# A change to a kernel

A Trainium2 kernel in Tile for eight cores. Each change is traced through the code before it is run; then its result is given, and at the end why.

## The inputs

From the reference program:

~~~python
kernel_name = 'mk_conv_preact_d2_conv_nchw512_9f81dd'
~~~

The reference program's inputs, by name, type and shape, before any split over the cores:

~~~text
x: bfloat16 [8, 512, 64, 64]
L0_conv_Wq: bfloat16 [512, 512]
L0_conv_bq: bfloat16 [512]
L0_conv_Wk: bfloat16 [512, 512]
L0_conv_bk: bfloat16 [512]
L0_conv_Wv: bfloat16 [512, 512]
L0_conv_bv: bfloat16 [512]
L1_conv_norm_g: bfloat16 [512]
L1_conv_norm_b: bfloat16 [512]
L1_conv_in_proj_w: bfloat16 [512, 128]
L1_conv_conv_w: bfloat16 [256, 4]
L1_conv_conv_b: bfloat16 [256]
L1_conv_x_proj_w: bfloat16 [40, 256]
L1_conv_dt_proj_w: bfloat16 [256, 8]
L1_conv_dt_proj_b: bfloat16 [256]
L1_conv_A_log: bfloat16 [256, 16]
L1_conv_D_param: bfloat16 [256]
L1_conv_out_proj_w: bfloat16 [128, 256]
L1_conv_proj_w: bfloat16 [512, 512]
L1_conv_proj_b: bfloat16 [512]
L1_conv_skip_scale: bfloat16 [1]
~~~

## The kernel

This version passes the check below. Parts that the changes do not touch are left out, as marked.

~~~python
from contextlib import ExitStack
import concourse.bass as bass
import concourse.tile as tile
from concourse import mybir
from concourse.libnrt import PhysicalAddress, get_dma_mask_from_physical
from concourse.replica_groups import logical_to_physical_core_id
F = mybir.ActivationFunctionType
ALU = mybir.AluOpType
AX = mybir.AxisListType
f32 = mybir.dt.float32
bf = mybir.dt.bfloat16
ET = mybir.EngineType
N_CORES = 8
C = 512
NC4 = 4
L = 4096
TM = 1024
TB = [512, 1024, 1024, 1024, 512]
NBLK = len(TB)
T0 = [sum(TB[:i]) for i in range(NBLK)]
DH = 2
S = 16
GROUPS = [list(range(N_CORES))]
def input_shard_spec():
    return {"x": (("core_a", "core_b", "hbm"), None, None, None)}
def kernel(tc: tile.TileContext, ins: dict, outs: list) -> None:
    nc = tc.nc
    out = outs[0]
    with ExitStack() as ctx:
        ctx.enter_context(nc.allow_low_precision(reason="bf16 operands, fp32 accumulation"))
        ctx.enter_context(nc.allow_non_contiguous_dma(reason="small parameter columns"))
        _body(nc, tc, ins, out, ctx)
def _body(nc, tc, ins, out, ctx):
    const = ctx.enter_context(tc.tile_pool(name="const", bufs=1))
    dram = ctx.enter_context(tc.tile_pool(name="dram", bufs=1, space=bass.MemoryType.DRAM))
    psm = ctx.enter_context(tc.tile_pool(name="psm", bufs=2, space=bass.MemoryType.PSUM))
    every = [
        dram.tile([N_CORES, 128, NC4 * TB[b]], bf, name=f"every{b}", tag=f"every{b}") for b in range(NBLK)
# ... lines 39 to 43 left out
    def P1(shape, dt, name):
        return const.tile(shape, dt, name=name, tag=name)
    def misc():
        return psm.tile([128, 512], f32, name="m", tag="m")
    x_sb = P1([128, NC4, L], bf, "x_sb")
# ... lines 49 to 53 left out
    prs = pro.enter_context(tc.tile_pool(name="pro", bufs=1))
    prp = pro.enter_context(tc.tile_pool(name="prp", bufs=1, space=bass.MemoryType.PSUM))
    def Q(shape, dt, name):
        return prs.tile(shape, dt, name=name, tag=name)
    wq = Q([128, 4, 512], bf, "wq")
    wk = Q([128, 4, 512], bf, "wk")
    wv = Q([128, 4, 512], bf, "wv")
    pw = Q([128, 4, 512], bf, "pw")
    ipw = Q([128, 4, 128], bf, "ipw")
    for t_, k_ in ((wq, "L0_conv_Wq"), (wk, "L0_conv_Wk"), (wv, "L0_conv_Wv")):
        nc.scalar.dma_start(out=t_[:], in_=ins[k_].rearrange("(n p) k -> p n k", p=128))
    bq_b = P1([128, 4], bf, "bq_b")
    nc.sync.dma_start(out=bq_b[:], in_=ins["L0_conv_bq"].rearrange("(n p) -> p n", p=128))
    nc.scalar.dma_start(out=ipw[:], in_=ins["L1_conv_in_proj_w"].rearrange("(n p) k -> p n k", p=128))
    xpw = Q([40, 256], bf, "xpw")
    nc.scalar.dma_start(out=xpw[:], in_=ins["L1_conv_x_proj_w"][:, :])
    dpw = Q([128, 2, 8], bf, "dpw")
    nc.scalar.dma_start(out=dpw[:], in_=ins["L1_conv_dt_proj_w"].rearrange("(n p) k -> p n k", p=128))
    opw = Q([128, 256], bf, "opw")
    nc.scalar.dma_start(out=opw[:], in_=ins["L1_conv_out_proj_w"][:, :])
    nc.scalar.dma_start(out=pw[:], in_=ins["L1_conv_proj_w"].rearrange("(n p) k -> p n k", p=128))
    ident = P1([128, 128], bf, "ident")
    nc.gpsimd.memset(ident[:], 0.0)
    nc.gpsimd.affine_select(
        out=ident[:], in_=ident[:], compare_op=ALU.not_equal, fill=1.0,
        base=0, pattern=[[-1, 128]], channel_multiplier=1,
    )
    grp = P1([128, 128], f32, "grp")
    nc.gpsimd.memset(grp[:], 1.0 / (16.0 * L))
    g3 = grp[:].rearrange("p (a b) -> p a b", b=16)
    nc.gpsimd.affine_select(
        out=g3, in_=g3, compare_op=ALU.is_ge, fill=0.0,
        base=0, pattern=[[-16, 8], [0, 16]], channel_multiplier=1,
# ... lines 87 to 89 left out
        base=15, pattern=[[16, 8], [0, 16]], channel_multiplier=-1,
    )
    ones_c = P1([128, 128], bf, "ones_c")
    nc.vector.memset(ones_c[:], 1.0 / C)
    dummy = P1([128, 1], f32, "dummy")
    nc.vector.memset(dummy[:], 1.0)
    ztile = Q([128, 1024], bf, "ztile")
    nc.gpsimd.memset(ztile[:], 0.0)
    def col(name, n, src):
        raw = P1([128, n], bf, name + "_r")
        nc.sync.dma_start(out=raw[:], in_=src.rearrange("(n p) -> p n", p=128))
        o = P1([128, n], f32, name)
        return o, raw
    cols = {}
    for nm, n, k_ in (
        ("bv16", 4, "L0_conv_bv"), ("norm_g", 4, "L1_conv_norm_g"), ("norm_b", 4, "L1_conv_norm_b"),
        ("conv_b", 2, "L1_conv_conv_b"), ("dt_b", 2, "L1_conv_dt_proj_b"), ("dparam", 2, "L1_conv_D_param"),
        ("proj_b", 4, "L1_conv_proj_b"),
    ):
        cols[nm] = col(nm, n, ins[k_])
    conv_wr = P1([128, 2, 4], bf, "conv_wr")
    nc.sync.dma_start(out=conv_wr[:], in_=ins["L1_conv_conv_w"].rearrange("(n p) k -> p n k", p=128))
    alog = P1([128, 2, S], bf, "alog")
    nc.sync.dma_start(out=alog[:], in_=ins["L1_conv_A_log"].rearrange("(n p) k -> p n k", p=128))
    skip_r = P1([128, 1], bf, "skip_r")
    nc.sync.dma_start(out=skip_r[:], in_=ins["L1_conv_skip_scale"].rearrange("(a b) -> a b", b=1).broadcast_to([128, 1]))
    g_row = Q([128, 512], bf, "g_row")
    nc.sync.dma_start(out=g_row[:], in_=ins["L1_conv_norm_g"].rearrange("(a b) -> a b", a=1).broadcast_to([128, 512]))
    b_row = Q([128, 512], bf, "b_row")
    nc.sync.dma_start(out=b_row[:], in_=ins["L1_conv_norm_b"].rearrange("(a b) -> a b", a=1).broadcast_to([128, 512]))
    dgb = []
    for i in range(2):
        d = dram.tile([4, 128, 128 * S], bf, name=f"dgb{i}", tag=f"dgb{i}")
        for tt in range(4):
            nc.sync.dma_start(
                out=d[tt].rearrange("p (a f) -> p a f", a=2), in_=ztile[:].unsqueeze(1).broadcast_to([128, 2, 1024])
            )
        dgb.append(d)
    norm_g, norm_b, conv_b, dt_b, dparam, proj_b, bv16 = (
        cols[k_][0] for k_ in ("norm_g", "norm_b", "conv_b", "dt_b", "dparam", "proj_b", "bv16")
    )
    conv_w = P1([128, 2, 4], f32, "conv_w")
# ... lines 132 to 135 left out
    w_xi = P1([128, 4, 2, 128], bf, "w_xi")
    w_z = P1([128, 2, 128], bf, "w_z")
    w_xpA = P1([128, 2, 24], bf, "w_xpA")
    w_xpB = P1([128, 2, 16], bf, "w_xpB")
    w_dt = P1([8, 256], bf, "w_dt")
    w_o = P1([128, 2, 128], bf, "w_o")
    w_p = P1([128, 4, 512], bf, "w_p")
    bias_o = P1([128, 4], f32, "bias_o")
# ... lines 144 to 147 left out
    for nm in ("norm_g", "norm_b", "conv_b", "dt_b", "dparam", "proj_b"):
        nc.gpsimd.tensor_copy(cols[nm][0][:], cols[nm][1][:])
    nc.gpsimd.tensor_copy(conv_w[:], conv_wr[:])
    nc.gpsimd.tensor_copy(skip_f[:], skip_r[:])
    wc = Q([128, 4, 2, 128], bf, "wc")
    for k in range(4):
        for h in range(2):
            nc.gpsimd.tensor_scalar(wc[:, k, h], ipw[:, h], conv_w[:, h, k : k + 1], None, ALU.mult)
    nc.gpsimd.tensor_scalar(skI[:], ident[:], skip_f[:, 0:1], None, ALU.mult)
    for h in range(2):
        nc.gpsimd.tensor_scalar(dI[:, h], ident[:], dparam[:, h : h + 1], None, ALU.mult)
    pg = Q([128, 4, 512], bf, "pg")
    jb = Q([128, 4, 512], bf, "jb")
    for oi in range(4):
        nc.gpsimd.tensor_tensor(pg[:, oi], pw[:, oi], g_row[:], ALU.mult)
    for oi in range(4):
        nc.gpsimd.tensor_tensor(jb[:, oi], pw[:, oi], b_row[:], ALU.mult)
    def wtp(dst, src, rows, eng):
        ps = prp.tile([128, 1024], bf, name="wt", tag="wt", bufs=2)
        w = src[0].shape[0]
        for i, s_ in enumerate(src):
            nc.tensor.transpose(ps[:rows, i * w : (i + 1) * w], s_, ident[:w, :w])
        p = ps[:rows, : len(src) * w]
        if eng == "a":
            nc.scalar.copy(dst, p)
        else:
            nc.vector.tensor_copy(dst, p)
    xs16 = Q([128, 4, 256], f32, "xs16")
    st = Q([128, 4, 2], f32, "st")
    sqj = Q([128, L], bf, "sqj")
    xavp = [prp.tile([128, 2, 256], f32, name=f"xav{i}", tag=f"xav{i}", bufs=1) for i in range(2)]
    xsp = prp.tile([128, 2, 256], f32, name="xsp", tag="xsp", bufs=1)
    def xav_mm(c):
        v = x_sb[:, c].rearrange("p (a i w j) -> p a i w j", a=16, i=4, w=16)
        o = xavp[c // 2][:, c % 2].rearrange("p (a w) -> p a w", w=16)
        for i in range(4):
            for j in range(4):
                nc.tensor.matmul(o, ident[:], v[:, :, i, :, j], start=(i == 0 and j == 0), stop=(i == 3 and j == 3))
    def xs_mm(c):
        v = x_sb[:, c].rearrange("p (n k) -> p n k", k=16)
        for k in range(16):
            nc.tensor.matmul(xsp[:, c - 2], ident[:], v[:, :, k], start=(k == 0), stop=(k == 15))
    for c in range(3):
        nc.scalar.activation(sqj[:], x_sb[:, c], F.Square, accum_out=st[:, c, 1:2])
    for c in range(2):
        nc.vector.tensor_reduce(xs16[:, c], x_sb[:, c].rearrange("p (n k) -> p n k", k=16), AX.X, ALU.add)
    nc.vector.tensor_reduce(st[:, 0:2, 0], xs16[:, 0:2], AX.X, ALU.add)
    sqk = Q([128, L], bf, "sqk")
    nc.vector.scalar_tensor_tensor(sqk[:], x_sb[:, 3], 1.0, x_sb[:, 3], ALU.mult, ALU.mult, accum_out=st[:, 3, 1:2])
    xav_mm(0)
    xav_mm(1)
    xav_mm(2)
    xs_mm(2)
    xs_mm(3)
    xav_mm(3)
    for c in (2, 3):
        nc.scalar.activation(xs16[:, c], xsp[:, c - 2], F.Copy, accum_out=st[:, c, 0:1])
    nc.scalar.activation(dummy[:], dummy[:], F.Abs_reciprocal_sqrt)
    def group_norm_coeffs(stats, r, q, nm):
        ps = misc()
        nc.tensor.matmul(ps[:, 0:8], grp[:], stats[:].rearrange("p c k -> p (c k)"), start=True, stop=True)
        mv = Q([128, 4, 2], f32, "mv" + nm)
        nc.vector.tensor_copy(mv[:].rearrange("p c k -> p (c k)"), ps[:, 0:8])
        va = Q([128, 4], f32, "va" + nm)
        nc.vector.tensor_tensor(va[:], mv[:, :, 0], mv[:, :, 0], ALU.mult)
        nc.vector.tensor_tensor(va[:], mv[:, :, 1], va[:], ALU.subtract)
        nc.vector.tensor_scalar(va[:], va[:], 0.0, 1e-5, ALU.max, ALU.add)
        nc.scalar.activation(r[:], va[:], F.Abs_reciprocal_sqrt)
        nc.vector.scalar_tensor_tensor(q[:], mv[:, :, 0], -1.0, r[:], ALU.mult, ALU.mult)
# ... lines 217 to 223 left out
    G = Q([128, 4, 512], bf, "G")
    for ci in range(4):
        ps = misc()
        for oi in range(4):
# ... lines 228 to 230 left out
    ps = misc()
    for ci in range(4):
        for oi in range(4):
# ... lines 234 to 239 left out
    RT = Q([128, 4, 256], bf, "RT")
    for ci in range(4):
        ps = misc()
        for cj in range(4):
            nc.tensor.matmul(ps[:, :256], G[:, cj, ci * 128 : (ci + 1) * 128], xa[:, cj], start=(cj == 0), stop=(cj == 3))
        nc.scalar.activation(RT[:, ci], ps[:, :256], F.Identity, bias=wkb[:, ci : ci + 1])
    for c in range(NC4):
        nc.vector.tensor_scalar(xv[:, c], xs16[:, c], r1[:, c : c + 1], q1b[:, c : c + 1], ALU.mult, ALU.add)
    wvT = Q([128, 4, 512], bf, "wvT")
    for j in range(4):
        wtp(wvT[:, j], [wv[:, i, j * 128 : (j + 1) * 128] for i in range(4)], 128, "v")
    V = Q([128, 2, 512], bf, "V")
    AT = Q([128, 2, 256], bf, "AT")
    Ab = Q([128, 2, 256], bf, "Ab")
    isq = float(C) ** -0.5
    nc.scalar.activation(dummy[:], dummy[:], F.Exp)
    scp, mxs, es, sms = [], [], [], []
    for n in range(2):
        ps = misc()
        for ci in range(4):
            nc.tensor.matmul(ps[:, :256], RT[:, ci, n * 128 : (n + 1) * 128], xa[:, ci], start=(ci == 0), stop=(ci == 3))
        scp.append(ps)
    for n in range(2):
        mx = Q([128, 1], f32, f"mx{n}")
        nc.vector.tensor_reduce(mx[:], scp[n][:, :256], AX.X, ALU.max)
        nc.vector.tensor_scalar(mx[:], mx[:], -isq, None, ALU.mult)
        e = Q([128, 256], f32, f"e{n}")
        sm = Q([128, 1], f32, f"sm{n}")
        nc.scalar.activation(e[:], scp[n][:, :256], F.Exp, bias=mx[:, 0:1], scale=isq, accum_out=sm[:, 0:1])
        es.append(e)
        sms.append(sm)
    for n in range(2):
        nc.vector.reciprocal(sms[n][:], sms[n][:])
        nc.vector.tensor_scalar(Ab[:, n], es[n][:], sms[n][:, 0:1], None, ALU.mult)
    nc.scalar.activation(A_neg[:], alog[:], F.Exp)
    nc.gpsimd.tensor_scalar(A_neg[:], A_neg[:], -1.0, None, ALU.mult)
    nc.scalar.activation(dummy[:], dummy[:], F.Abs_reciprocal_sqrt)
    for m in range(2):
        ps = prp.tile([128, 512], f32, name="wt", tag="wt", bufs=2)
        for ci in range(4):
            nc.tensor.matmul(ps[:], xv[:, ci, m * 128 : (m + 1) * 128], wvT[:, ci], start=(ci == 0), stop=(ci == 3))
        nc.scalar.copy(V[:, m], ps[:])
    for m in range(2):
        wtp(AT[:, m], [Ab[:, n, m * 128 : (m + 1) * 128] for n in range(2)], 128, "v" if m else "a")
    st2 = Q([128, 4, 2], f32, "st2")
    so = Q([128, 4], f32, "so")
    so2 = Q([128, 4], f32, "so2")
    w1 = Q([128, 4, 256], f32, "w1")
    xs2 = Q([128, 4, 256], f32, "xs2")
    nc.vector.tensor_scalar(xs2[:], xs16[:], 2.0, None, ALU.mult)
    for co in range(4):
        ps = misc()
        for m in range(2):
            nc.tensor.matmul(ps[:, :256], V[:, m, co * 128 : (co + 1) * 128], AT[:, m], start=(m == 0), stop=(m == 1))
        nc.scalar.activation(o_bf[:, co], ps[:, :256], F.Identity, bias=bv16[:, co : co + 1], accum_out=so[:, co : co + 1])
        nc.vector.scalar_tensor_tensor(w1[:, co], o_bf[:, co], 16.0, xs2[:, co], ALU.mult, ALU.add)
        nc.vector.scalar_tensor_tensor(w1[:, co], w1[:, co], 1.0, o_bf[:, co], ALU.mult, ALU.mult, accum_out=so2[:, co : co + 1])
    nc.vector.scalar_tensor_tensor(st2[:, :, 0], so[:], 16.0, st[:, :, 0], ALU.mult, ALU.add)
    nc.vector.tensor_tensor(st2[:, :, 1], st[:, :, 1], so2[:], ALU.add)
    for k in range(4):
        wtp(w_xi[:, k].rearrange("p h e -> p (h e)"), [wc[:, k, h] for h in range(2)], 128, "a" if k % 2 else "v")
    group_norm_coeffs(st2, r2, q2, "2")
    wtp(w_z[:].rearrange("p h e -> p (h e)"), [ipw[:, 2 + h] for h in range(2)], 128, "v")
    for h in range(2):
        ps = prp.tile([128, 1024], bf, name="wt", tag="wt", bufs=2)
        nc.tensor.transpose(ps[:, :40], xpw[:, h * 128 : (h + 1) * 128], ident[:40, :40])
        nc.vector.tensor_copy(w_xpA[:, h, 0:8], ps[:, 0:8])
        nc.vector.tensor_copy(w_xpB[:, h], ps[:, 8:24])
        nc.vector.tensor_copy(w_xpA[:, h, 8:24], ps[:, 24:40])
    wtp(w_dt[:], [dpw[:, h] for h in range(2)], 8, "v")
    wtp(w_o[:].rearrange("p h e -> p (h e)"), [opw[:, h * 128 : (h + 1) * 128] for h in range(2)], 128, "v")
    rs = Q([128, 4], f32, "rs")
    bo = Q([128, 4], f32, "bo")
    def late_w():
        nc.vector.tensor_reduce(bo[:], jb[:], AX.X, ALU.add)
        nc.vector.tensor_tensor(bias_o[:], bo[:], proj_b[:], ALU.add)
        nc.vector.tensor_reduce(rs[:], pg[:], AX.X, ALU.add)
        nc.vector.tensor_scalar(rs[:], rs[:], 1.0 / C, None, ALU.mult)
        for oi in range(4):
            nc.vector.tensor_scalar(pg[:, oi], pg[:, oi], rs[:, oi : oi + 1], None, ALU.subtract)
        for j in range(4):
            wtp(w_p[:, j], [pg[:, i, j * 128 : (j + 1) * 128] for i in range(4)], 128, "a")
    late_w()
    pro.close()
    _main(nc, tc, ctx, out, dict(locals()))
def _main(nc, tc, ctx, out, g):
    x_sb, ident, ones_c = g["x_sb"], g["ident"], g["ones_c"]
    norm_g, norm_b, conv_b, dt_b = g["norm_g"], g["norm_b"], g["conv_b"], g["dt_b"]
    A_neg, skI, dI = g["A_neg"], g["skI"], g["dI"]
    w_xi, w_z, w_xpA, w_xpB, w_dt, w_o, w_p = (g[k] for k in ("w_xi", "w_z", "w_xpA", "w_xpB", "w_dt", "w_o", "w_p"))
    bias_o, o_bf, r2, q2, psm, const = (g[k] for k in ("bias_o", "o_bf", "r2", "q2", "psm", "const"))
    every, cc, pid, dgb = g["every"], g["cc"], g["pid"], g["dgb"]
    NK = NBLK * NC4
    UN = DH * S
    NU = NK * UN
    DA_BUFS = 6
    Y_LAG = 3
    CB_AHEAD = 3
    work = ctx.enter_context(tc.tile_pool(name="work", bufs=2))
    psu = ctx.enter_context(tc.tile_pool(name="psu", bufs=2, space=bass.MemoryType.PSUM))
    psy = ctx.enter_context(tc.tile_pool(name="psy", bufs=1, space=bass.MemoryType.PSUM))
    drs = ctx.enter_context(tc.tile_pool(name="drs", bufs=2, space=bass.MemoryType.DRAM))
    def misc():
        return psm.tile([128, 512], f32, name="m", tag="m")
    def miscb():
        return psm.tile([128, 1024], bf, name="mb", tag="m")
    def W(shape, dt, tag, bufs=2):
        return work.tile(shape, dt, name=tag, tag=tag, bufs=bufs)
    hstate = const.tile([128, NC4 * UN], bf, name="hstate", tag="hstate")
# ... lines 349 to 351 left out
    def dga_init():
        for i in range(2):
            d = g["dram"].tile([8, 128, 64 * S], bf, name=f"dga{i}", tag=f"dga{i}")
            for q in range(2):
                nc.sync.dma_start(
                    out=d[q * 4 : q * 4 + 4].rearrange("t p f -> p t f"), in_=ztile[:].unsqueeze(1).broadcast_to([128, 4, TM])
                )
            dga.append(d)
    dga_init()
    HS = [slice(j * 512, (j + 1) * 512) for j in range(2)]
    hooks = {}
    def at(n, f, *a):
        hooks.setdefault(n, []).append((f, a))
    def run_now(seq):
        for _, f, a in sorted(seq, key=lambda e: e[0]):
            f(*a)
    xn_t, st, ymt = {}, {}, {}
    def stats_tasks(src, TL, need_mu, base, t_sq, add):
        nj = TL // 512
        b = {}
        def sq(j):
            s = W([128, NC4, 512], bf, "t4", 1)
            nc.scalar.activation(s[:], src()[:, :, HS[j]], F.Square)
            b["sq"] = s
        def pm(j):
            p = misc()
            for c in range(NC4):
                nc.tensor.matmul(p[:], ones_c[:], src()[:, c, HS[j]], start=(c == 0), stop=(c == 3))
            b["pm"] = p
        def m2(j):
            if j == 0:
                b["va"] = W([128, TM], f32, "va", 1)
                b["rstd"] = W([128, TM], bf, "rstd", 1)
                if need_mu:
                    b["mu"] = W([128, TM], bf, "mu", 1)
            nc.scalar.activation(b["va"][:, HS[j]], b["pm"][:], F.Square)
            if need_mu:
                nc.scalar.copy(b["mu"][:, HS[j]], b["pm"][:])
        def pq(j):
            p = misc()
            for c in range(NC4):
                nc.tensor.matmul(p[:], ones_c[:], b["sq"][:, c], start=(c == 0), stop=(c == 3))
            b["pq"] = p
        def va(j):
            v = b["va"][:, HS[j]]
            nc.vector.tensor_tensor(v, b["pq"][:], v, ALU.subtract)
            if j == nj - 1:
                v = b["va"][:, :TL]
                nc.vector.tensor_scalar(v, v, 0.0, 1e-5, ALU.max, ALU.add)
        def rsq():
            nc.scalar.activation(b["rstd"][:, :TL], b["va"][:, :TL], F.Abs_reciprocal_sqrt)
        for j in range(nj):
            add(base + 2 * j, sq, j)
            add(base + 2 * j, pm, j)
            add(base + 2 * j + 1, m2, j)
            add(base + 2 * j + 1, pq, j)
            add(base + 2 * j + 2, va, j)
        add(max(t_sq, base + 2 * nj + 1), rsq)
        return b
    def ln_in_tasks(blk, t_h, t_st, t_sq, t_nm, add):
        t0, TL = T0[blk], TB[blk]
        nj = TL // 512
        box = {}
        def hp(c, j):
            if not box:
                box["hb"] = W([128, NC4, TL], bf, "hb", 1)
            ps = misc()
            a = t0 + j * 512
            nc.tensor.matmul(ps[:], ident[:], x_sb[:, c, a : a + 512], start=True, stop=False)
            ob = o_bf[:, c, a // 16 : a // 16 + 32].unsqueeze(2).broadcast_to([128, 32, 16])
            nc.tensor.matmul(ps[:].rearrange("p (a b) -> p a b", b=16), ident[:], ob, start=False, stop=True)
            box[c, j] = ps
        def ha(c, j):
            nc.scalar.activation(box["hb"][:, c, HS[j]], box.pop((c, j))[:], F.Identity, bias=q2[:, c : c + 1], scale=r2[:, c : c + 1])
        for c in range(NC4):
            for j in range(nj):
                add(t_h + c, hp, c, j)
            for j in range(nj):
                add(t_h + c + 1, ha, c, j)
        b = stats_tasks(lambda: box["hb"], TL, True, t_st, t_sq, add)
        def norm(c):
            xn = W([128, 3 + TM], bf, "xn", 6)
            if blk == 0:
                nc.vector.memset(xn[:, 0:3], 0.0)
            else:
                pT = TB[blk - 1]
                nc.vector.tensor_copy(xn[:, 0:3], xn_t[blk - 1, c][:, pT : pT + 3])
            d = box["hb"][:, c]
            nc.vector.tensor_tensor(d, d, b["mu"][:, :TL], ALU.subtract)
            nc.vector.tensor_tensor(d, d, b["rstd"][:, :TL], ALU.mult)
            xn_t[blk, c] = xn
        def xna(c):
            nc.scalar.activation(xn_t[blk, c][:, 3 : 3 + TL], box["hb"][:, c], F.Identity, bias=norm_b[:, c : c + 1], scale=norm_g[:, c : c + 1])
        for c in range(NC4):
            add(t_nm + c, norm, c)
            add(t_nm + c + 1, xna, c)
    def stage_a_tasks(k, w, add):
        blk, c = divmod(k, NC4)
        TL = TB[blk]
        nj = TL // 512
        wide = TL == 512
        NT = 4 if wide else 8
        dg = (dgb if wide else dga)[k % 2]
        d = {}
        st[k] = d
        ps_ = {}
        def alloc():
            d["xc"] = W([128, DH, TL], bf, "xc")
            d["zs"] = W([128, DH, TL], bf, "zs")
            d["dt"] = W([128, DH, TL], bf, "dt")
            d["dtxT"] = W([128, NT, 256], bf, "dtxT")
            d["diag"] = W([128, NT, 128 if wide else 64, S], bf, "diag")
            d["cd"] = drs.tile([S, TL], bf, name="cd", tag="cd", bufs=2)
            d["xn"] = xn_t[blk, c]
        def s1p(h, j, z):
            ps = misc()
            xn = d["xn"]
            if z:
                nc.tensor.matmul(ps[:], w_z[:, h], xn[:, 3 + j * 512 : 515 + j * 512], start=True, stop=True)
            else:
                for tap in range(4):
                    nc.tensor.matmul(ps[:], w_xi[:, tap, h], xn[:, tap + j * 512 : tap + j * 512 + 512], start=(tap == 0), stop=(tap == 3))
            ps_[h, j, z] = ps
        def s1a(h, j, z):
            ps = ps_.pop((h, j, z))
            if z:
                nc.scalar.activation(d["zs"][:, h, HS[j]], ps[:], F.Silu)
            else:
                nc.scalar.activation(d["xc"][:, h, HS[j]], ps[:], F.Silu, bias=conv_b[:, h : h + 1])
        order = [(h, j, zz) for j in range(nj) for h in range(DH) for zz in range(2)]
        no = len(order)
        add(w, alloc)
        add(w, s1p, *order[0])
        add(w, s1p, *order[1])
        nw = no // 2
        for i, o in enumerate(order):
            add(w + 1 + i // 2, s1a, *o)
            if i + 2 < no:
                add(w + 1 + i // 2, s1p, *order[i + 2])
        def rp(j):
            if j == 0:
                d["rows"] = W([24, TL], bf, "rows", 1)
            ps = misc()
            for h in range(DH):
                nc.tensor.matmul(ps[:24], w_xpA[:, h], d["xc"][:, h, HS[j]], start=(h == 0), stop=(h == 1))
            ps_["r", j] = ps
        def ra(j):
            nc.scalar.copy(d["rows"][:, HS[j]], ps_.pop(("r", j))[:24])
        def cdd():
            nc.sync.dma_start(out=d["cd"][:], in_=d["rows"][8:24])
        def bp():
            ps = misc()
            for tt in range(NT):
                o = ps[:, tt * S : (tt + 1) * S]
                for q in range(1 if wide else 2):
                    if wide:
                        sl, o = slice(tt * 128, tt * 128 + 128), ps[:, tt * S : (tt + 1) * S]
                    else:
                        sl, o = slice(q * 512 + tt * 64, q * 512 + tt * 64 + 64), ps[q * 64 : q * 64 + 64, tt * S : (tt + 1) * S]
                    for h in range(DH):
                        nc.tensor.matmul(o, d["xc"][:, h, sl], w_xpB[:, h], start=(h == 0), stop=(h == 1))
            ps_["b"] = ps
        def ba():
            d["bT"] = W([128, NT, S], bf, "bT", 1)
            nc.scalar.copy(d["bT"][:].rearrange("p t s -> p (t s)"), ps_.pop("b")[:, : NT * S])
        def dgw():
            P = 128 if wide else 64
            for q in range(128 // P):
                v = dg[:, q * P : (q + 1) * P, 0:S]
                ap = [list(a) for a in v.ap]
                dst = bass.AP(v.tensor, v.offset, [[P * S + S, P], ap[0], [1, S]])
                nc.sync.dma_start(out=dst, in_=d["bT"][q * P : (q + 1) * P])
        def dgr(tt):
            nc.sync.dma_start(out=d["diag"][:, tt], in_=dg[tt].rearrange("p (i s) -> p i s", s=S))
        w2 = w + nw + 1
        for j in range(nj):
            add(w2, rp, j)
            add(w2 + 1, ra, j)
        add(w2 + 1, bp)
        add(w2 + 2, ba)
        add(w2 + 2, cdd)
        add(w2 + 3, dgw)
        for tt in range(NT):
            add(w2 + 5 + tt, dgr, tt)
        def dp(h, j):
            ps = misc()
            nc.tensor.matmul(ps[:], w_dt[:, h * 128 : (h + 1) * 128], d["rows"][0:8, HS[j]], start=True, stop=True)
            ps_["d", h, j] = ps
        def da(h, j):
            nc.scalar.activation(d["dt"][:, h, HS[j]], ps_.pop(("d", h, j))[:], F.Softplus, bias=dt_b[:, h : h + 1])
        w3 = w2 + 3
        od = [(h, j) for h in range(DH) for j in range(nj)]
        add(w3, dp, *od[0])
        add(w3, dp, *od[1])
        for i, o in enumerate(od):
            add(w3 + 1, da, *o)
            if i + 2 < len(od):
                add(w3 + 1, dp, *od[i + 2])
        def dx():
            d["dtx"] = W([128, DH, TL], bf, "t4", 1)
            nc.vector.tensor_tensor(d["dtx"][:], d["dt"][:], d["xc"][:], ALU.mult)
        def tpp(tg):
            ps = miscb()
            for i in range(4):
                tt = tg * 4 + i
                for h in range(DH):
                    o = slice(i * 256 + h * 128, i * 256 + h * 128 + 128)
                    if wide:
                        nc.tensor.transpose(ps[:, o], d["dtx"][:, h, tt * 128 : tt * 128 + 128], ident[:])
                    else:
                        for q in range(2):
                            sl = d["dtx"][:, h, q * 512 + tt * 64 : q * 512 + tt * 64 + 64]
                            nc.tensor.transpose(ps[q * 64 : q * 64 + 64, o], sl, ident[:])
            ps_["t", tg] = ps
        def tpa(tg):
            nc.scalar.copy(d["dtxT"][:, tg * 4 : tg * 4 + 4].rearrange("p t d -> p (t d)"), ps_.pop(("t", tg))[:])
        w4 = w3 + 3
        add(w4 - 1, dx)
        for tg in range(NT // 4):
            add(w4 + tg, tpp, tg)
            add(w4 + tg + 1, tpa, tg)
        return [w + 1 + i for i in range(nw)]
    def info(n):
        k, i = divmod(n, UN)
        h, s = divmod(i, S)
        return k, i, h, s, TB[k // NC4]
    def exp_u(n):
        k, i, h, s, TL = info(n)
        t = W([128, TM], f32, "dA", DA_BUFS)
        nc.scalar.activation(t[:, :TL], st[k]["dt"][:, h], F.Exp, scale=A_neg[:, h, s : s + 1])
        dA[n] = t
    def cb_u(n):
        k, i, h, s, TL = info(n)
        t = W([128, TM], bf, "cb", 5)
        nc.sync.dma_start(out=t[:, :TL], in_=st[k]["cd"][s : s + 1, :].broadcast_to([128, TL]))
        cb[n] = t
    def mm_u(n):
        k, i, h, s, TL = info(n)
        d = st[k]
        t = psu.tile([128, TM], f32, name="u", tag="u")
# ... lines 592 to 602 left out
    def scan_u(n):
        k, i, h, s, TL = info(n)
        blk, c = divmod(k, NC4)
        t = W([128, TM], bf, "hh", 4)
        idx = c * UN + i
        init = 0.0 if blk == 0 else hstate[:, idx : idx + 1]
        nc.vector.tensor_tensor_scan(t[:, :TL], dA.pop(n)[:, :TL], u.pop(n)[:, :TL], init, ALU.mult, ALU.add)
        hh[n] = t
    def z_u(n):
        k, i, h, s, TL = info(n)
        blk, c = divmod(k, NC4)
        t = W([128, TM], bf, "z", 4)
        nc.gpsimd.tensor_tensor(t[:, :TL], hh[n][:, :TL], cb.pop(n)[:, :TL], ALU.mult)
        if blk < NBLK - 1:
            idx = c * UN + i
            nc.gpsimd.tensor_copy(hstate[:, idx : idx + 1], hh[n][:, TL - 1 : TL])
        z[n] = t
    def y_u(n):
        k, i, h, s, TL = info(n)
        if s == 0:
            ybox[0] = psy.tile([128, TM], f32, name="y", tag="y")
        y = ybox[0]
        zz = z.pop(n)
        for j in range(TL // 512):
            nc.tensor.matmul(y[:, HS[j]], ident[:], zz[:, HS[j]], start=(s == 0), stop=False)
            if s == S - 1:
                nc.tensor.matmul(y[:, HS[j]], dI[:, h], st[k]["xc"][:, h, HS[j]], start=False, stop=True)
    def ycopy(k, h):
        TL = TB[k // NC4]
        if h == 0:
            st[k]["yg"] = W([128, DH, TL], bf, "yg", 1)
        nc.scalar.copy(st[k]["yg"][:, h], ybox[0][:, :TL])
    def gate(k, h):
        v = st[k]["yg"][:, h]
        nc.vector.tensor_tensor(v, v, st[k]["zs"][:, h], ALU.mult)
    def op_p(k, j):
        blk, c = divmod(k, NC4)
        d = st[k]
        ps = misc()
        for h in range(DH):
            nc.tensor.matmul(ps[:], w_o[:, h], d["yg"][:, h, HS[j]], start=(h == 0), stop=False)
        nc.tensor.matmul(ps[:], skI[:], d["xn"][:, 3 + j * 512 : 515 + j * 512], start=False, stop=True)
        d["op", j] = ps
    def op_a(k, j):
        blk, c = divmod(k, NC4)
        if c == 0 and j == 0:
            ymt[blk] = W([128, NC4, TB[blk]], bf, "ym", 1)
        nc.scalar.copy(ymt[blk][:, c, HS[j]], st[k].pop(("op", j))[:])
    def final_tasks(blk, t_st, t_sq, t_nm, t_pr, t_send, t_out, add, pieces):
        t0, TL = T0[blk], TB[blk]
        nj = TL // 512
        box = {}
        b = stats_tasks(lambda: ymt[blk], TL, False, t_st, t_sq, add)
        def norm(c):
            v = ymt[blk][:, c]
            nc.vector.tensor_tensor(v, v, b["rstd"][:, :TL], ALU.mult)
        for c in range(NC4):
            add(t_nm + c // 2, norm, c)
        def pp(o, j):
            if not box:
                box["osb"] = W([128, NC4, TL], bf, "hb", 1)
            ym = ymt[blk]
            a = t0 + j * 512
            ps = misc()
            for c in range(NC4):
                nc.tensor.matmul(ps[:], w_p[:, c, o * 128 : (o + 1) * 128], ym[:, c, HS[j]], start=(c == 0), stop=False)
            nc.tensor.matmul(ps[:], ident[:], x_sb[:, o, a : a + 512], start=False, stop=False)
            ob = o_bf[:, o, a // 16 : a // 16 + 32].unsqueeze(2).broadcast_to([128, 32, 16])
            nc.tensor.matmul(ps[:].rearrange("p (a b) -> p a b", b=16), ident[:], ob, start=False, stop=True)
            box[o, j] = ps
        def pa(o, j):
            nc.scalar.activation(box["osb"][:, o, HS[j]], box.pop((o, j))[:], F.Identity, bias=bias_o[:, o : o + 1])
        i = 0
        for o in range(NC4):
            for j in range(nj):
                add(t_pr + i, pp, o, j)
                add(t_pr + i + 1, pa, o, j)
                i += 1
        od = out.rearrange("r (c p) h w -> r c p (h w)", p=128)
        def send(pi, c0, c1):
            osb = box["osb"]
            recv = cc.sems[blk + pi]
            cols = slice(c0 * TL, c1 * TL)
            for arm in tc.SwitchCoreId([ET.Pool], n=128):
                rank = arm.logical % N_CORES
                root = logical_to_physical_core_id(arm.logical - rank)
                pa_ = PhysicalAddress.from_phys(root)
                cc.remote_dma(
                    every[blk][rank][:, cols], osb[:, c0:c1].rearrange("p c t -> p (c t)"), remote_sem=recv,
                    pid=pa_.pnc, routing_id=pa_.rid, dma_engine_mask=get_dma_mask_from_physical(arm.pa.phys, root),
                )
                if rank == 0:
                    inc = 0
                    for r in range(N_CORES):
                        src = logical_to_physical_core_id(arm.logical + r)
                        inc += bin(get_dma_mask_from_physical(src, root)).count("1")
                    cc.wait_inc(recv, inc, acquire=[every[blk][r][:, cols] for r in range(N_CORES)])
        def put(rc):
            with tc.If(pid == 0):
                for r, c0, c1 in rc:
                    nc.sync.dma_start(
                        out=od[r, c0:c1, :, t0 : t0 + TL].rearrange("c p t -> p c t"),
                        in_=every[blk][r][:, c0 * TL : c1 * TL].rearrange("p (c t) -> p c t", t=TL),
                    )
        if pieces == 1:
            add(t_send, send, 0, 0, NC4)
            allp = [(r, c, c + 1) for r in range(N_CORES) for c in range(NC4)]
            for i in range(0, 32, 2):
                add(t_out + 3 * (i // 2), put, allp[i : i + 2])
        else:
            h = NC4 // pieces
            for p in range(pieces):
                add(t_pr + nj * h * (p + 1), send, p, p * h, (p + 1) * h)
            for p in range(pieces):
                add(t_send + p, put, [(r, p * h, (p + 1) * h) for r in range(N_CORES)])
    dA, cb, u, hh, z, ybox = {}, {}, {}, {}, {}, [None]
    pre = []
    ln_in_tasks(0, 0, 5, 9, 11, lambda n, f, *a: pre.append((n, f, a)))
    stage_a_tasks(0, 20, lambda n, f, *a: pre.append((n, f, a)))
    run_now(pre)
    noexp = set()
    SIL = 11
    for k in range(NK):
        blk, c = divmod(k, NC4)
        o = k * UN
        nj = TB[(k - 1) // NC4] // 512
        if k > 0:
            at(o + 4, gate, k - 1, 1)
            for j in range(nj):
                at(o + 5, op_p, k - 1, j)
                at(o + 6, op_a, k - 1, j)
        at(o + 20, gate, k, 0)
        if c == 0 and blk > 0:
            final_tasks(blk - 1, o + 6, o + 11, o + 16, o + 23, o + UN + 2, o + UN + 8, at, 1)
        if c == 2 and blk + 1 < NBLK:
            ln_in_tasks(blk + 1, o + 22, o + 27, o + 32, o + 33, at)
        if k + 1 < NK:
            noexp.update(stage_a_tasks(k + 1, o + SIL, at))
    for n in range(CB_AHEAD):
        cb_u(n)
# ... lines 743 to 770 left out
    def padd(n, f, *a):
        post.append((n, f, a))
# ... lines 773 to 780 left out
~~~

## The check

Each version is built for the chip and then run in the instruction-level simulator with its race detector on. The run must end, and the outputs must be finite and agree with the reference within bounds. A version can fail by a data race, a semaphore race, a deadlock, NaN or inf, wrong values, a read of memory that it has not written, or a refusal by the build. The simulator fills memory that was never written with NaN and refuses most reads of bytes that still belong to an earlier tile. Tile gives a tile its slot at its first write; tiles of one tag take their slots in the order in which the code first writes them, while other ready work may be reordered; a deadlock over slots is found when the kernel is built.

## Change 1, to the kernel above

~~~diff
--- before.py
+++ after.py
@@ -61,17 +61,16 @@
     pw = Q([128, 4, 512], bf, "pw")
     ipw = Q([128, 4, 128], bf, "ipw")
     for t_, k_ in ((wq, "L0_conv_Wq"), (wk, "L0_conv_Wk"), (wv, "L0_conv_Wv")):
-        nc.scalar.dma_start(out=t_[:], in_=ins[k_].rearrange("(n p) k -> p n k", p=128))
+        nc.sync.dma_start(out=t_[:], in_=ins[k_].rearrange("(n p) k -> p n k", p=128))
     bq_b = P1([128, 4], bf, "bq_b")
     nc.sync.dma_start(out=bq_b[:], in_=ins["L0_conv_bq"].rearrange("(n p) -> p n", p=128))
-    nc.scalar.dma_start(out=ipw[:], in_=ins["L1_conv_in_proj_w"].rearrange("(n p) k -> p n k", p=128))
+    nc.sync.dma_start(out=ipw[:], in_=ins["L1_conv_in_proj_w"].rearrange("(n p) k -> p n k", p=128))
     xpw = Q([40, 256], bf, "xpw")
-    nc.scalar.dma_start(out=xpw[:], in_=ins["L1_conv_x_proj_w"][:, :])
+    nc.sync.dma_start(out=xpw[:], in_=ins["L1_conv_x_proj_w"][:, :])
     dpw = Q([128, 2, 8], bf, "dpw")
-    nc.scalar.dma_start(out=dpw[:], in_=ins["L1_conv_dt_proj_w"].rearrange("(n p) k -> p n k", p=128))
+    nc.sync.dma_start(out=dpw[:], in_=ins["L1_conv_dt_proj_w"].rearrange("(n p) k -> p n k", p=128))
     opw = Q([128, 256], bf, "opw")
-    nc.scalar.dma_start(out=opw[:], in_=ins["L1_conv_out_proj_w"][:, :])
-    nc.scalar.dma_start(out=pw[:], in_=ins["L1_conv_proj_w"].rearrange("(n p) k -> p n k", p=128))
+    nc.sync.dma_start(out=opw[:], in_=ins["L1_conv_out_proj_w"][:, :])
     ident = P1([128, 128], bf, "ident")
     nc.gpsimd.memset(ident[:], 0.0)
     nc.gpsimd.affine_select(
@@ -117,6 +116,7 @@
     nc.sync.dma_start(out=g_row[:], in_=ins["L1_conv_norm_g"].rearrange("(a b) -> a b", a=1).broadcast_to([128, 512]))
     b_row = Q([128, 512], bf, "b_row")
     nc.sync.dma_start(out=b_row[:], in_=ins["L1_conv_norm_b"].rearrange("(a b) -> a b", a=1).broadcast_to([128, 512]))
+    nc.sync.dma_start(out=pw[:], in_=ins["L1_conv_proj_w"].rearrange("(n p) k -> p n k", p=128))
     dgb = []
     for i in range(2):
         d = dram.tile([4, 128, 128 * S], bf, name=f"dgb{i}", tag=f"dgb{i}")
@@ -158,10 +158,8 @@
         nc.gpsimd.tensor_scalar(dI[:, h], ident[:], dparam[:, h : h + 1], None, ALU.mult)
     pg = Q([128, 4, 512], bf, "pg")
     jb = Q([128, 4, 512], bf, "jb")
-    for oi in range(4):
-        nc.gpsimd.tensor_tensor(pg[:, oi], pw[:, oi], g_row[:], ALU.mult)
-    for oi in range(4):
-        nc.gpsimd.tensor_tensor(jb[:, oi], pw[:, oi], b_row[:], ALU.mult)
+    rs = Q([128, 4], f32, "rs")
+    bo = Q([128, 4], f32, "bo")
     def wtp(dst, src, rows, eng):
         ps = prp.tile([128, 1024], bf, name="wt", tag="wt", bufs=2)
         w = src[0].shape[0]
@@ -187,13 +185,17 @@
         v = x_sb[:, c].rearrange("p (n k) -> p n k", k=16)
         for k in range(16):
             nc.tensor.matmul(xsp[:, c - 2], ident[:], v[:, :, k], start=(k == 0), stop=(k == 15))
+    st3 = Q([128, 2], f32, "st3")
+    HL = L // 2
     for c in range(3):
         nc.scalar.activation(sqj[:], x_sb[:, c], F.Square, accum_out=st[:, c, 1:2])
+    nc.scalar.activation(sqj[:, :HL], x_sb[:, 3, :HL], F.Square, accum_out=st3[:, 0:1])
     for c in range(2):
         nc.vector.tensor_reduce(xs16[:, c], x_sb[:, c].rearrange("p (n k) -> p n k", k=16), AX.X, ALU.add)
     nc.vector.tensor_reduce(st[:, 0:2, 0], xs16[:, 0:2], AX.X, ALU.add)
-    sqk = Q([128, L], bf, "sqk")
-    nc.vector.scalar_tensor_tensor(sqk[:], x_sb[:, 3], 1.0, x_sb[:, 3], ALU.mult, ALU.mult, accum_out=st[:, 3, 1:2])
+    sqk = Q([128, HL], bf, "sqk")
+    nc.vector.scalar_tensor_tensor(sqk[:], x_sb[:, 3, HL:], 1.0, x_sb[:, 3, HL:], ALU.mult, ALU.mult, accum_out=st3[:, 1:2])
+    nc.vector.tensor_tensor(st[:, 3, 1:2], st3[:, 0:1], st3[:, 1:2], ALU.add)
     xav_mm(0)
     xav_mm(1)
     xav_mm(2)
@@ -248,6 +250,8 @@
     wvT = Q([128, 4, 512], bf, "wvT")
     for j in range(4):
         wtp(wvT[:, j], [wv[:, i, j * 128 : (j + 1) * 128] for i in range(4)], 128, "v")
+    for oi in range(4):
+        nc.vector.scalar_tensor_tensor(pg[:, oi], pw[:, oi], 1.0, g_row[:], ALU.mult, ALU.mult, accum_out=rs[:, oi : oi + 1])
     V = Q([128, 2, 512], bf, "V")
     AT = Q([128, 2, 256], bf, "AT")
     Ab = Q([128, 2, 256], bf, "Ab")
@@ -271,6 +275,9 @@
     for n in range(2):
         nc.vector.reciprocal(sms[n][:], sms[n][:])
         nc.vector.tensor_scalar(Ab[:, n], es[n][:], sms[n][:, 0:1], None, ALU.mult)
+    for oi in range(4):
+        nc.vector.scalar_tensor_tensor(jb[:, oi], pw[:, oi], 1.0, b_row[:], ALU.mult, ALU.mult, accum_out=bo[:, oi : oi + 1])
+    nc.vector.tensor_tensor(bias_o[:], bo[:], proj_b[:], ALU.add)
     nc.scalar.activation(A_neg[:], alog[:], F.Exp)
     nc.gpsimd.tensor_scalar(A_neg[:], A_neg[:], -1.0, None, ALU.mult)
     nc.scalar.activation(dummy[:], dummy[:], F.Abs_reciprocal_sqrt)
@@ -279,6 +286,8 @@
         for ci in range(4):
             nc.tensor.matmul(ps[:], xv[:, ci, m * 128 : (m + 1) * 128], wvT[:, ci], start=(ci == 0), stop=(ci == 3))
         nc.scalar.copy(V[:, m], ps[:])
+    for k in range(4):
+        wtp(w_xi[:, k].rearrange("p h e -> p (h e)"), [wc[:, k, h] for h in range(2)], 128, "v")
     for m in range(2):
         wtp(AT[:, m], [Ab[:, n, m * 128 : (m + 1) * 128] for n in range(2)], 128, "v" if m else "a")
     st2 = Q([128, 4, 2], f32, "st2")
@@ -287,6 +296,18 @@
     w1 = Q([128, 4, 256], f32, "w1")
     xs2 = Q([128, 4, 256], f32, "xs2")
     nc.vector.tensor_scalar(xs2[:], xs16[:], 2.0, None, ALU.mult)
+    wtp(w_z[:].rearrange("p h e -> p (h e)"), [ipw[:, 2 + h] for h in range(2)], 128, "v")
+    for h in range(2):
+        ps = prp.tile([128, 1024], bf, name="wt", tag="wt", bufs=2)
+        nc.tensor.transpose(ps[:, :40], xpw[:, h * 128 : (h + 1) * 128], ident[:40, :40])
+        nc.vector.tensor_copy(w_xpA[:, h, 0:8], ps[:, 0:8])
+        nc.vector.tensor_copy(w_xpB[:, h], ps[:, 8:24])
+        nc.vector.tensor_copy(w_xpA[:, h, 8:24], ps[:, 24:40])
+    wtp(w_dt[:], [dpw[:, h] for h in range(2)], 8, "v")
+    wtp(w_o[:].rearrange("p h e -> p (h e)"), [opw[:, h * 128 : (h + 1) * 128] for h in range(2)], 128, "v")
+    nc.vector.tensor_scalar(rs[:], rs[:], 1.0 / C, None, ALU.mult)
+    for oi in range(4):
+        nc.vector.tensor_scalar(pg[:, oi], pg[:, oi], rs[:, oi : oi + 1], None, ALU.subtract)
     for co in range(4):
         ps = misc()
         for m in range(2):
@@ -296,34 +317,13 @@
         nc.vector.scalar_tensor_tensor(w1[:, co], w1[:, co], 1.0, o_bf[:, co], ALU.mult, ALU.mult, accum_out=so2[:, co : co + 1])
     nc.vector.scalar_tensor_tensor(st2[:, :, 0], so[:], 16.0, st[:, :, 0], ALU.mult, ALU.add)
     nc.vector.tensor_tensor(st2[:, :, 1], st[:, :, 1], so2[:], ALU.add)
-    for k in range(4):
-        wtp(w_xi[:, k].rearrange("p h e -> p (h e)"), [wc[:, k, h] for h in range(2)], 128, "a" if k % 2 else "v")
     group_norm_coeffs(st2, r2, q2, "2")
-    wtp(w_z[:].rearrange("p h e -> p (h e)"), [ipw[:, 2 + h] for h in range(2)], 128, "v")
-    for h in range(2):
-        ps = prp.tile([128, 1024], bf, name="wt", tag="wt", bufs=2)
-        nc.tensor.transpose(ps[:, :40], xpw[:, h * 128 : (h + 1) * 128], ident[:40, :40])
-        nc.vector.tensor_copy(w_xpA[:, h, 0:8], ps[:, 0:8])
-        nc.vector.tensor_copy(w_xpB[:, h], ps[:, 8:24])
-        nc.vector.tensor_copy(w_xpA[:, h, 8:24], ps[:, 24:40])
-    wtp(w_dt[:], [dpw[:, h] for h in range(2)], 8, "v")
-    wtp(w_o[:].rearrange("p h e -> p (h e)"), [opw[:, h * 128 : (h + 1) * 128] for h in range(2)], 128, "v")
-    rs = Q([128, 4], f32, "rs")
-    bo = Q([128, 4], f32, "bo")
-    def late_w():
-        nc.vector.tensor_reduce(bo[:], jb[:], AX.X, ALU.add)
-        nc.vector.tensor_tensor(bias_o[:], bo[:], proj_b[:], ALU.add)
-        nc.vector.tensor_reduce(rs[:], pg[:], AX.X, ALU.add)
-        nc.vector.tensor_scalar(rs[:], rs[:], 1.0 / C, None, ALU.mult)
-        for oi in range(4):
-            nc.vector.tensor_scalar(pg[:, oi], pg[:, oi], rs[:, oi : oi + 1], None, ALU.subtract)
-        for j in range(4):
-            wtp(w_p[:, j], [pg[:, i, j * 128 : (j + 1) * 128] for i in range(4)], 128, "a")
-    late_w()
+    for j in range(4):
+        wtp(w_p[:, j], [pg[:, i, j * 128 : (j + 1) * 128] for i in range(4)], 128, "v")
     pro.close()
     _main(nc, tc, ctx, out, dict(locals()))
 def _main(nc, tc, ctx, out, g):
-    x_sb, ident, ones_c = g["x_sb"], g["ident"], g["ones_c"]
+    x_sb, ident, ones_c, dummy = g["x_sb"], g["ident"], g["ones_c"], g["dummy"]
     norm_g, norm_b, conv_b, dt_b = g["norm_g"], g["norm_b"], g["conv_b"], g["dt_b"]
     A_neg, skI, dI = g["A_neg"], g["skI"], g["dI"]
     w_xi, w_z, w_xpA, w_xpB, w_dt, w_o, w_p = (g[k] for k in ("w_xi", "w_z", "w_xpA", "w_xpB", "w_dt", "w_o", "w_p"))
@@ -366,12 +366,16 @@
         for _, f, a in sorted(seq, key=lambda e: e[0]):
             f(*a)
     xn_t, st, ymt = {}, {}, {}
-    def stats_tasks(src, TL, need_mu, base, t_sq, add):
+    def stats_tasks(src, TL, need_mu, base, t_sq, add, first=False):
         nj = TL // 512
         b = {}
         def sq(j):
             s = W([128, NC4, 512], bf, "t4", 1)
-            nc.scalar.activation(s[:], src()[:, :, HS[j]], F.Square)
+            if first:
+                for c in range(NC4):
+                    nc.vector.tensor_tensor(s[:, c], src()[:, c, HS[j]], src()[:, c, HS[j]], ALU.mult)
+            else:
+                nc.scalar.activation(s[:], src()[:, :, HS[j]], F.Square)
             b["sq"] = s
         def pm(j):
             p = misc()
@@ -400,6 +404,8 @@
                 nc.vector.tensor_scalar(v, v, 0.0, 1e-5, ALU.max, ALU.add)
         def rsq():
             nc.scalar.activation(b["rstd"][:, :TL], b["va"][:, :TL], F.Abs_reciprocal_sqrt)
+            if first:
+                nc.scalar.activation(dummy[:], dummy[:], F.Silu)
         for j in range(nj):
             add(base + 2 * j, sq, j)
             add(base + 2 * j, pm, j)
@@ -408,7 +414,7 @@
             add(base + 2 * j + 2, va, j)
         add(max(t_sq, base + 2 * nj + 1), rsq)
         return b
-    def ln_in_tasks(blk, t_h, t_st, t_sq, t_nm, add):
+    def ln_in_tasks(blk, t_h, t_st, t_sq, t_nm, add, add_rest=None):
         t0, TL = T0[blk], TB[blk]
         nj = TL // 512
         box = {}
@@ -428,7 +434,7 @@
                 add(t_h + c, hp, c, j)
             for j in range(nj):
                 add(t_h + c + 1, ha, c, j)
-        b = stats_tasks(lambda: box["hb"], TL, True, t_st, t_sq, add)
+        b = stats_tasks(lambda: box["hb"], TL, True, t_st, t_sq, add, add_rest is not None)
         def norm(c):
             xn = W([128, 3 + TM], bf, "xn", 6)
             if blk == 0:
@@ -443,8 +449,9 @@
         def xna(c):
             nc.scalar.activation(xn_t[blk, c][:, 3 : 3 + TL], box["hb"][:, c], F.Identity, bias=norm_b[:, c : c + 1], scale=norm_g[:, c : c + 1])
         for c in range(NC4):
-            add(t_nm + c, norm, c)
-            add(t_nm + c + 1, xna, c)
+            ad, t = (add, t_nm) if c == 0 or add_rest is None else (add_rest, 0)
+            ad(t + c, norm, c)
+            ad(t + c + 1, xna, c)
     def stage_a_tasks(k, w, add):
         blk, c = divmod(k, NC4)
         TL = TB[blk]
@@ -479,15 +486,25 @@
             else:
                 nc.scalar.activation(d["xc"][:, h, HS[j]], ps[:], F.Silu, bias=conv_b[:, h : h + 1])
         order = [(h, j, zz) for j in range(nj) for h in range(DH) for zz in range(2)]
+        if k == 0:
+            order = [(h, 0, zz) for zz in range(2) for h in range(DH)]
         no = len(order)
         add(w, alloc)
         add(w, s1p, *order[0])
         add(w, s1p, *order[1])
         nw = no // 2
-        for i, o in enumerate(order):
-            add(w + 1 + i // 2, s1a, *o)
-            if i + 2 < no:
-                add(w + 1 + i // 2, s1p, *order[i + 2])
+        if k == 0:
+            add(w + 1, s1a, *order[0])
+            add(w + 1, s1a, *order[1])
+            add(w + 1.6, s1p, *order[2])
+            add(w + 1.7, s1p, *order[3])
+            add(w + 1.8, s1a, *order[2])
+            add(w + 2, s1a, *order[3])
+        else:
+            for i, o in enumerate(order):
+                add(w + 1 + i // 2, s1a, *o)
+                if i + 2 < no:
+                    add(w + 1 + i // 2, s1p, *order[i + 2])
         def rp(j):
             if j == 0:
                 d["rows"] = W([24, TL], bf, "rows", 1)
@@ -523,16 +540,33 @@
                 nc.sync.dma_start(out=dst, in_=d["bT"][q * P : (q + 1) * P])
         def dgr(tt):
             nc.sync.dma_start(out=d["diag"][:, tt], in_=dg[tt].rearrange("p (i s) -> p i s", s=S))
+        def dgx(tt, eng):
+            eng.tensor_tensor(
+                d["diag"][:, tt], ident[:].unsqueeze(2).broadcast_to([128, 128, S]),
+                d["bT"][:, tt].unsqueeze(1).broadcast_to([128, 128, S]), ALU.mult,
+            )
         w2 = w + nw + 1
-        for j in range(nj):
-            add(w2, rp, j)
-            add(w2 + 1, ra, j)
-        add(w2 + 1, bp)
-        add(w2 + 2, ba)
-        add(w2 + 2, cdd)
-        add(w2 + 3, dgw)
-        for tt in range(NT):
-            add(w2 + 5 + tt, dgr, tt)
+        if k == 0:
+            w2 = w + 1.5
+            add(w2, rp, 0)
+            add(w2 + 0.15, ra, 0)
+            add(w2 + 0.4, bp)
+            add(w2 + 0.6, ba)
+            add(w2 + 0.6, cdd)
+            add(w2 + 0.6, dgw)
+            add(w2 + 2.1, dgx, 2, nc.gpsimd)
+            add(w2 + 2.1, dgx, 0, nc.vector)
+            add(w2 + 2.2, dgr, 3)
+        else:
+            for j in range(nj):
+                add(w2, rp, j)
+                add(w2 + 1, ra, j)
+            add(w2 + 1, bp)
+            add(w2 + 2, ba)
+            add(w2 + 2, cdd)
+            add(w2 + 3, dgw)
+            for tt in range(NT):
+                add(w2 + 5 + tt, dgr, tt)
         def dp(h, j):
             ps = misc()
             nc.tensor.matmul(ps[:], w_dt[:, h * 128 : (h + 1) * 128], d["rows"][0:8, HS[j]], start=True, stop=True)
@@ -540,6 +574,9 @@
         def da(h, j):
             nc.scalar.activation(d["dt"][:, h, HS[j]], ps_.pop(("d", h, j))[:], F.Softplus, bias=dt_b[:, h : h + 1])
         w3 = w2 + 3
+        if k == 0:
+            add(w3 + 2, lambda: nc.scalar.activation(dummy[:], dummy[:], F.Exp))
+            add(w3 + 5.1, dgx, 1, nc.vector)
         od = [(h, j) for h in range(DH) for j in range(nj)]
         add(w3, dp, *od[0])
         add(w3, dp, *od[1])
@@ -565,7 +602,7 @@
             ps_["t", tg] = ps
         def tpa(tg):
             nc.scalar.copy(d["dtxT"][:, tg * 4 : tg * 4 + 4].rearrange("p t d -> p (t d)"), ps_.pop(("t", tg))[:])
-        w4 = w3 + 3
+        w4 = w3 + 5
         add(w4 - 1, dx)
         for tg in range(NT // 4):
             add(w4 + tg, tpp, tg)
@@ -648,7 +685,7 @@
         if c == 0 and j == 0:
             ymt[blk] = W([128, NC4, TB[blk]], bf, "ym", 1)
         nc.scalar.copy(ymt[blk][:, c, HS[j]], st[k].pop(("op", j))[:])
-    def final_tasks(blk, t_st, t_sq, t_nm, t_pr, t_send, t_out, add, pieces):
+    def final_tasks(blk, t_st, t_sq, t_nm, t_pr, t_send, t_out, add, pieces, sp=1):
         t0, TL = T0[blk], TB[blk]
         nj = TL // 512
         box = {}
@@ -677,7 +714,7 @@
             for j in range(nj):
                 add(t_pr + i, pp, o, j)
                 add(t_pr + i + 1, pa, o, j)
-                i += 1
+                i += sp
         od = out.rearrange("r (c p) h w -> r c p (h w)", p=128)
         def send(pi, c0, c1):
             osb = box["osb"]
@@ -717,7 +754,7 @@
                 add(t_send + p, put, [(r, p * h, (p + 1) * h) for r in range(N_CORES)])
     dA, cb, u, hh, z, ybox = {}, {}, {}, {}, {}, [None]
     pre = []
-    ln_in_tasks(0, 0, 5, 9, 11, lambda n, f, *a: pre.append((n, f, a)))
+    ln_in_tasks(0, 0, 5, 9, 11, lambda n, f, *a: pre.append((n, f, a)), at)
     stage_a_tasks(0, 20, lambda n, f, *a: pre.append((n, f, a)))
     run_now(pre)
     noexp = set()
@@ -733,7 +770,10 @@
                 at(o + 6, op_a, k - 1, j)
         at(o + 20, gate, k, 0)
         if c == 0 and blk > 0:
-            final_tasks(blk - 1, o + 6, o + 11, o + 16, o + 23, o + UN + 2, o + UN + 8, at, 1)
+            if TB[blk] == 512:
+                final_tasks(blk - 1, o + 6, o + 11, o + 13, o + 15, o + UN + 2, o + UN + 8, at, 1, 2)
+            else:
+                final_tasks(blk - 1, o + 6, o + 11, o + 16, o + 23, o + UN + 2, o + UN + 8, at, 1)
         if c == 2 and blk + 1 < NBLK:
             ln_in_tasks(blk + 1, o + 22, o + 27, o + 32, o + 33, at)
         if k + 1 < NK:
~~~

### Trace

**Step 1. The diff in order.**
1. The loads of `wq`, `wk`, `wv`, `ipw`, `xpw`, `dpw`, `opw` move from the scalar queue to sync. The load of `pw` moves to sync, after `b_row`.
2. The GpSimd products into `pg` and `jb` go. `rs` and `bo` are created earlier.
3. The square sum of x chunk 3 is split: ACT takes columns 0:2048, VectorE 2048:4096, into `st3` [128,2], summed into `st[:,3,1:2]`. `sqk` halves.
4. VectorE forms `pg` and `jb` with `accum_out` into `rs`, `bo`, and `bias_o` moves up.
5. The transposes of `w_xi`, `w_z`, `w_xpA/B`, `w_dt`, `w_o` move earlier (PSUM tag `wt`, 2 slots); the `w_p` copies go to VectorE; `late_w` goes.
6. `stats_tasks` gains `first`: VectorE squares and a dummy `Silu`.
7. `ln_in_tasks` gains `add_rest`: chunks 1 to 3 of block 0 go to hooks.
8. `stage_a_tasks(0)` gets a new order with fractional keys; `dgx` builds three of the four diagonals.
9. `w4` is `w3 + 5` for every k.
10. `final_tasks` gains `sp`; the last block's call changes times.

**Step 2. Weight loads and removed GpSimd work.** Who writes `pw` before its first read? The DMA after `b_row` does; the reads are the new `scalar_tensor_tensor` lines, placed after the `wvT` transposes. `g_row` and `b_row` are loaded before that too. Tile orders DMA against reader, so queue choice carries no order that is needed. GpSimd still makes `wc`, `skI`, `dI`, with their inputs unchanged.

**Step 3. Is the split square sum complete?** `HL = 2048`. ACT writes `st3[:, 0:1]`, VectorE writes `st3[:, 1:2]`, and the add fills `st[:, 3, 1:2]`, the same element as before. The halves are disjoint and cover 4096. `sqj` is reused on one engine. Nothing else reads `sqk` in the printed lines.

**Step 4. `rs` and `bo`.** Does `accum_out` with mult, mult give a sum? The kept line for `so2` uses that form as a sum of products, so `rs[:, oi]` is the sum over k of `pw*g_row`, which the old `tensor_reduce` of `pg` gave. The trip oi=0 writes column 0, oi=3 column 3; all four exist before `rs * 1/C`. `bo` feeds `bias_o = bo + proj_b`, with `proj_b` copied by GpSimd earlier. Then `pg[:, oi] - rs` runs, and only afterwards `wtp(w_p...)` transposes `pg`. All operands are SBUF tensors starting at partition 0, which meets the Trainium skill's VectorE advice that two SBUF inputs of one instruction start in the same quadrant.

**Step 5. Moved transposes.** Could slots of `wt` cycle? Order: four `wvT`, V m=0, V m=1, four `w_xi`, two AT, `w_z`, two `xpw`, `w_dt`, `w_o`, later four `w_p`. Each tile's only reader is one copy (three for `xpw`), depending on that tile alone. `w_xi` needs `wc`, which GpSimd finishes before `A_neg`'s multiply in code, with no input from these transposes. `misc` tiles are another pool. No cycle forms. VectorE reads bf16 PSUM, which is legal.

**Step 6. `first` and the dummy.** `sq(0)` writes all four c of the `t4` tile from `hb`, so `pq` reads only written columns. `dummy` comes in as `g["dummy"]`; it is a const tile set to 1.0, then passed through Abs_reciprocal_sqrt, Exp and Abs_reciprocal_sqrt: about 0.61. Silu gives about 0.39, Exp about 1.5. It stays finite and feeds no result.

**Step 7. Postponed norms.** Is a chunk's `xn` missing when read? `norm(0)` is at 11 and `xna(0)` at 12 in `pre`; stage A for k=0 starts at 20. Hooks get `norm(1)` at 1, `xna(1)` at 2, up to `norm(3)` at 3, `xna(3)` at 4. `stage_a_tasks(1)` reads `xn_t[0, 1]` in `alloc` at hook 11, k=2 at 43, k=3 at 75. `hb`, `mu`, `rstd` have one slot each; the next writers come with block 1's tasks at 64+22=86 and later. The loop that runs hooks is left out; hook 11 was already used, and nothing printed excludes 1 to 4.

**Step 8. Stage A for k=0, by key.** w=20, no=4, order (0,0,0),(1,0,0),(0,0,1),(1,0,1).
20: alloc, s1p0, s1p1. 21: s1a0, s1a1, so both halves of `xc` exist. 21.5: rp. 21.6: s1p2. 21.65: ra frees rp's slot. 21.7: s1p3 takes it. 21.8: s1a2 frees the other. 21.9: bp takes it. 22: s1a3. 22.1: ba, cdd, dgw. 23.6: dgx 2 and 0. 23.7: dgr 3. 24.5: dp twice. 25.5: da twice. 26.5: Exp. 28.5: dx. 29.5: tpp. 29.6: dgx 1. 30.5: tpa.
Two `m` slots suffice at every point. `rows` is written at 21.65 before cdd and dp; both halves of `dt` precede dx. `run_now` sorts stably, so fractions are fine.

**Step 9. Are the diagonals right and complete?** TB[0]=512 gives wide, NT=4. The set is {2, 0, 1} by dgx plus 3 by dgr: four of four. dgx gives diag[p,i,s] = ident[p,i]*bT[p,tt,s]. The DMA way writes row p at element p*(128*16+16), that is row p, i=p, the same value. Both inputs broadcast to [128,128,16] in SBUF and GpSimd touches no PSUM. `bT` has one slot; its next writer is stage A of k=1, after dgx 1 in code, and Tile holds it for that reader. dgw on `dgb[0]` still fills every tt before dgr 3; the next dgw there is k=2.

**Step 10. `w4` two later.** Do dtx and `dtxT` still fit? Non-wide: w=o+11, nw=4, w2=o+16, w3=o+19, dx at o+23, tpp o+24 and 25, tpa o+25 and 26. `t4` is next wanted by ln stats at o+27. The diag reads reach o+28 (w2+5+7), later than tpa, so any use by the partly omitted `mm_u` that tolerates the diag also tolerates `dtxT`.
With c==2, hook 24 holds hp, hp, then tpp: three `m` tiles for two slots. The earlier layout already met that at hook 22. Each reader (ha, tpa) needs only its own tile, so the third write simply waits.

**Step 11. Last block's `final_tasks`.** k=16, o=512, blk-1=3, nj=2. rsq at max(o+11, 6+4+1)=o+11; norms o+13 and 14; pp at 15, 17, ..., 29; pa at 16, ..., 30; send o+34. `ym` is rewritten by `op_a(16)` at o+38, after pp's end. `hb`: block 4's ln used it until 448+37=485, before 527. At hook 17, pp then two dp contend for two slots; pa at 18 needs only pp, so dp waits and goes on.

**Step 12. Weighing.** No fault was found. SBUF shrinks by about 4 KiB in the prologue and no main-pool tile grows. The riskiest new access is `dgx` on a broadcast `ident` and `bT`, closed by `add(w2 + 0.6, ba)` ahead of it and by the four tt being covered. What remains is the omitted hook loop. The forecast is that the version will pass.

Verdict before the run: it passes the check (chance of passing: 88 in 100).

### Result

The version passed the check.

## Why change 1 passed

A near version deadlocked:

~~~text
concourse.bass_interp.DeadlockException: Deadlock detected!
Tile m_739 (needed by I-740, InstMatmult from kernel.py::505) is waiting for a slot of tag 'm' (without tag= or offset=, a tile's tag is its name) of pool 'psm' (bufs=2); all of that tag's slots are held by m_733, m_736.
If the tiles on a line above must be live at the same time, raise bufs= for their tag or give some of them another tag.
Core 0, ins I-741, InstMatmult from kernel.py::505 deadlocked waiting for instruction I-740, InstMatmult from kernel.py::505 to start in instruction I-741
[cut]
~~~

From that version to this one:

~~~diff
--- before.py
+++ after.py
@@ -494,8 +494,16 @@
         add(w, s1p, *order[1])
         nw = no // 2
-        for i, o in enumerate(order):
-            add(w + 1 + i // 2, s1a, *o)
-            if i + 2 < no:
-                add(w + 1 + i // 2, s1p, *order[i + 2])
+        if k == 0:
+            add(w + 1, s1a, *order[0])
+            add(w + 1, s1a, *order[1])
+            add(w + 1.6, s1p, *order[2])
+            add(w + 1.7, s1p, *order[3])
+            add(w + 1.8, s1a, *order[2])
+            add(w + 2, s1a, *order[3])
+        else:
+            for i, o in enumerate(order):
+                add(w + 1 + i // 2, s1a, *o)
+                if i + 2 < no:
+                    add(w + 1 + i // 2, s1p, *order[i + 2])
         def rp(j):
             if j == 0:
@@ -542,9 +550,9 @@
             w2 = w + 1.5
             add(w2, rp, 0)
-            add(w2 + 0.1, ra, 0)
-            add(w2 + 2, bp)
-            add(w2 + 2, ba)
-            add(w2 + 2, cdd)
-            add(w2 + 2, dgw)
+            add(w2 + 0.15, ra, 0)
+            add(w2 + 0.4, bp)
+            add(w2 + 0.6, ba)
+            add(w2 + 0.6, cdd)
+            add(w2 + 0.6, dgw)
             add(w2 + 2.1, dgx, 2, nc.gpsimd)
             add(w2 + 2.1, dgx, 0, nc.vector)
~~~

Tag `m` of `psm` has two slots, so each first write needs an earlier tile whose reader can still run. Chunk 0 of stage A is where the near version broke this.

In the near version the `enumerate(order)` loop put `s1p(order[2])` and `s1p(order[3])` at w+1 = 21 and their readers at 22. `rp` came at 21.5 and `ra` at 21.6. The message fits: m_733 and m_736 are the two z tiles, and m_739 is `rp`'s tile. Allocation order and spacing support this: after m_736 come its matmul, the `rows` tile, m_739, then I-740 and I-741. `rp` waits for a slot that only `s1a` can free. In code, `s1a` stands behind `ra` on ScalarE, and `ra` needs `rp`. The message does not name `ra`, so that half of the cycle is likely. The two-slot rule comes from the message. That ScalarE keeps this written order comes from `tc.manual_schedule()`, in the lines left out.

In the passing version `rp` is written at 21.5 with both older tiles already read at 21. Then come `s1p` 21.6, `ra` 21.65, `s1p` 21.7, `s1a` 21.8 and `bp` 21.9. Each first write finds its slot's reader earlier in the code. Moving `s1p` to `add(w + 1.6, ...)` and `add(w + 1.7, ...)` does this.

On a chip. No chip run of this version is shown, and a pass in the simulator leaves that open.

The trace in hindsight. The forecast was right. Step 8 decided it: its ordering of the keys for k=0 shows never more than two live `m` tiles. 

Step 10's ground, "Each reader (ha, tpa) needs only its own tile, so the third write simply waits", is not enough alone: `s1a` in the near version also needed only its own tile, and that version deadlocked. What differs, by the printed `add` order, is that `ha` precedes `tpa` on ScalarE, as `pa` precedes `da` in step 11, whereas `ra` preceded `s1a`.

Steps 7, 10 and 11 rest on the omitted hook loop, and step 10 on the omitted part of `mm_u`. The pass settles those doubts for the simulator only.

To carry over. When tasks sharing a two-slot PSUM tag are re-timed, list first writes and readers in key order. For any third tile, check that the reader freeing a slot does not stand behind that tile's own reader on the same engine.
